# A change to a kernel

A Trainium2 kernel in raw Bass. Each change is traced through the code before it is run; then its result is given, and at the end why.

## The inputs

From the reference program:

~~~python
kernel_name = 'mk_conv_preact_d4_conv_nhwc256_r4_b1da8f'
~~~

The reference program's inputs, by name, type and shape:

~~~text
x: float32 [2, 64, 64, 64]
L0_conv_gcn_weight: float32 [256, 256]
L0_conv_gcn_bias: float32 [256]
L0_conv_gcn_qw: float32 [64, 256]
L0_conv_gcn_qb: float32 [64]
L0_conv_gcn_kw: float32 [64, 256]
L0_conv_gcn_kb: float32 [64]
L0_conv_gcn_vw: float32 [256, 256]
L0_conv_gcn_vb: float32 [256]
L0_conv_qw: float32 [64, 256]
L0_conv_qb: float32 [64]
L0_conv_kw: float32 [64, 256]
L0_conv_kb: float32 [64]
L0_conv_vw: float32 [256, 256]
L0_conv_vb: float32 [256]
L1_conv_W_in: float32 [256, 64]
L1_conv_W_conv: float32 [128, 1, 4]
L1_conv_b_conv: float32 [128]
L1_conv_W_xproj: float32 [36, 128]
L1_conv_W_dt: float32 [128, 4]
L1_conv_b_dt: float32 [128]
L1_conv_A_log: float32 [128, 16]
L1_conv_D_param: float32 [128]
L1_conv_W_out: float32 [64, 128]
L1_conv_gamma: float32 [64]
L1_conv_beta: float32 [64]
L2_conv_t_norm_w: float32 [2, 64]
L2_conv_t_Win: float32 [2, 64, 296]
L2_conv_t_Wconv: float32 [2, 160, 4]
L2_conv_t_bconv: float32 [2, 160]
L2_conv_t_dt_bias: float32 [2, 8]
L2_conv_t_A_log: float32 [2, 8]
L2_conv_t_D: float32 [2, 8]
L2_conv_t_gn_w: float32 [2, 128]
L2_conv_t_Wout: float32 [2, 128, 64]
L2_conv_b_norm_w: float32 [2, 64]
L2_conv_b_Win: float32 [2, 64, 296]
L2_conv_b_Wconv: float32 [2, 160, 4]
L2_conv_b_bconv: float32 [2, 160]
L2_conv_b_dt_bias: float32 [2, 8]
L2_conv_b_A_log: float32 [2, 8]
L2_conv_b_D: float32 [2, 8]
L2_conv_b_gn_w: float32 [2, 128]
L2_conv_b_Wout: float32 [2, 128, 64]
L3_conv_t_norm_w: float32 [2, 64]
L3_conv_t_Win: float32 [2, 64, 296]
L3_conv_t_Wconv: float32 [2, 160, 4]
L3_conv_t_bconv: float32 [2, 160]
L3_conv_t_dt_bias: float32 [2, 8]
L3_conv_t_A_log: float32 [2, 8]
L3_conv_t_D: float32 [2, 8]
L3_conv_t_gn_w: float32 [2, 128]
L3_conv_t_Wout: float32 [2, 128, 64]
L3_conv_b_norm_w: float32 [2, 64]
L3_conv_b_Win: float32 [2, 64, 296]
L3_conv_b_Wconv: float32 [2, 160, 4]
L3_conv_b_bconv: float32 [2, 160]
L3_conv_b_dt_bias: float32 [2, 8]
L3_conv_b_A_log: float32 [2, 8]
L3_conv_b_D: float32 [2, 8]
L3_conv_b_gn_w: float32 [2, 128]
L3_conv_b_Wout: float32 [2, 128, 64]
~~~

## The kernel

This version passes the check below. Parts that the changes do not touch are left out, as marked.

~~~python
from contextlib import ExitStack
import concourse.bass as bass
from concourse import mybir
F32 = mybir.dt.float32
BF16 = mybir.dt.bfloat16
ALU = mybir.AluOpType
ACT = mybir.ActivationFunctionType
AX = mybir.AxisListType
NB, L, CH = 2, 64, 64
P = NB * CH
TOK = L * L
BANK = 512
NCHUNK = TOK // BANK
NH, HP, NS = 8, 16, 16
PADL = L + 3
S1 = 16
J1 = 4
NK1 = L // J1
SEQ1 = NB * J1
LOG1P = (2.00000000788, 0.666663159351, 0.400248537234, 0.279614188352, 0.281746572615)
CONST_COLS = [("ident", 128), ("mean64", 128), ("pair", 128), ("ssum", 128), ("between", 64),
              ("span", 64), ("diag2", 64), ("stack", 64), ("maskdt", 8), ("dtrow", 2),
              ("mask16", 16), ("maskbc", 16), ("ones", 128), ("eps6", 1), ("eps6x4", 1), ("eps5", 1),
              ("interp", 512), ("wy", 64)]
CALL_COLS = [("wx", 128), ("cxa", 128), ("cxb", 128), ("wbc", 128), ("cbca", 128), ("cbcb", 128),
# ... lines 26 to 32 left out
def width(cols):
    return sum(n for _, n in cols)
def spans(cols):
    at, out = 0, {}
    for name, n in cols:
        out[name] = (at, at + n)
        at += n
    return out
def program(nc, x, consts, pool_sel, state_sel, l0w, l1w, callw, out):
    ctx = ExitStack()
    with ctx:
        sems = {}
        def sb(name, cols):
            return ctx.enter_context(nc.sbuf_tensor(name, [128, cols], F32))[:, :]
        def sg(name):
            if name not in sems:
                sems[name] = ctx.enter_context(nc.semaphore(name))
            return sems[name]
        class Order:
            def __init__(self, eng, name, base=0):
                self.eng, self.name, self.base, self.n = eng, name, base, 0
            def __call__(self, ins):
                self.n += 1
                ins.then_inc(sg(self.name), 1)
                self.eng.wait_ge(sg(self.name), self.base + self.n)
        bank = [ctx.enter_context(nc.psum_tensor(f"bank{i}", [128, BANK], F32))[:, :] for i in range(8)]
        X = sb("X", TOK)
        Y = sb("Y", TOK)
        XN = sb("XN", TOK)
        Z2 = sb("Z2", 2 * TOK)
        O = sb("O", TOK)
        SS = sb("SS", TOK)
        SQ = sb("SQ", TOK)
        cst = sb("cst", width(CONST_COLS))
        raws = [sb(f"raw{i}", width(CALL_COLS)) for i in range(2)]
        FW = sb("folded_weights", 1312)
        small = sb("small", 64)
        ring4 = sb("ring4", 4 * 512)
        work = sb("work", 6400)
        Cs, Ws, W0s, W1s = spans(CONST_COLS), spans(CALL_COLS), spans(L0_COLS), spans(L1_COLS)
        def C(name, parts=128):
            a, b = Cs[name]
            return cst[0:parts, a:b]
        ident = C("ident")
        X3, XN3, O3, SS3 = (t.rearrange("p (i j) -> p i j", j=L) for t in (X, XN, O, SS))
        Z24 = Z2.rearrange("p (h i j) -> p h i j", h=2, j=L)
        def axis(t3, direction, q, n=1):
            return t3[:, :, bass.ds(q, n)] if direction == 0 else t3[:, bass.ds(q, n), :]
        taken = [0]
        def part(cols):
            taken[0] += cols
            assert taken[0] <= 6400
            return work[:, taken[0] - cols:taken[0]]
        SA = [part(NB * L) for _ in range(2)]
        SB = [part(NB * L) for _ in range(2)]
        DTB = [part(128) for _ in range(2)]
        TX = [part(192) for _ in range(2)]
        UB = [part(64) for _ in range(2)]
        BB = [part(128) for _ in range(2)]
        C2 = [part(64) for _ in range(2)]
        DA = [part(32) for _ in range(2)]
        AM = [[part(512) for _ in range(2)] for _ in range(2)]
        GM = [part(64) for _ in range(2)]
        YZ = [part(128) for _ in range(4)]
        YQ = [part(128) for _ in range(2)]
        DK = [part(512) for _ in range(2)]
        XB = [ring4[:, 512 * r:512 * r + 256] for r in range(4)]
        X2 = [ring4[:, 512 * r + 256:512 * r + 512] for r in range(4)]
        MM = [sb(f"scores_times_decays{i}", 512) for i in range(2)]
        DT = sb("DT", 1024)
        dtw = [SS[:, 1024 * i:1024 * i + 1024] for i in range(3)]
        tz = [SQ[:, 512 * i:512 * i + 512] for i in range(2)]
        wxa, wxb = FW[:, 0:128], FW[:, 128:256]
        wbc = [FW[:, 256 + 128 * t:384 + 128 * t] for t in range(2)]
        wog = [FW[:, 512 + 128 * h:640 + 128 * h] for h in range(2)]
        Dhalf = FW[:, 768:1280]
        expA, bbc_half = FW[:, 1280:1296], FW[:, 1296:1297]
        PDT, PX, PBC = slice(0, 16), slice(16, 144), slice(144, 208)
# ... lines 111 to 117 left out
        def W0(name, parts=128):
            a, b = W0s[name]
            return w0[0:parts, a:b]
        def W1(name, parts=128):
            a, b = W1s[name]
            return w1[0:parts, a:b]
# ... lines 124 to 127 left out
        block = ctx.enter_context(nc.Block())
        def rounds(eng, mod_pre, call, mod_post):
            with eng.Fori(0, 2) as m:
                mod_pre(m)
                with eng.Fori(0, 2) as n:
                    for d in range(2):
                        call(m, n, d, eng.snap(m * 4 + n * 2 + d))
                mod_post(m)
        def tiles(eng, c, first, last, step, lead=0):
            T0 = eng.snap(c * L)
            for tau in range(first, 8):
                step(tau, T0, tau)
            with eng.Fori(0, 14 - lead) as it:
                q0 = eng.snap(it * 4)
                T = eng.snap(T0 + q0)
                for u in range(4):
                    step(u + 8, T, None, q0)
            for tau in range(L - 4 * lead, last):
                step(tau, T0, tau)
        def part_of(known, offset):
            return known is None or 0 <= known + offset < L
        def later(known, offset, k):
            return known is None or known + offset >= k
        def y_value(m, n, d):
            return m * 5 + n * 2 + d + 1
        @block.sync
        def _(sp):
            sp.dma_start(cst, consts).then_inc(sg("constants_loaded"), 16)
# ... lines 156 to 164 left out
            with sp.Fori(0, 3) as r:
                for d in range(2):
                    sp.wait_ge(sg(f"block_done{d}"), r + 1)
                    sp.dma_start(raws[d], callw[bass.ds(r * 2 + d + 2, 1)].rearrange("a p n -> p (a n)")).then_inc(
                        sg(f"block_weights_loaded{d}"), 16)
            for b in range(NB):
# ... lines 171 to 179 left out
        def _(pe):
            mm, tr = nc.tensor.matmul, nc.tensor.transpose
            def groupnorm(g):
                pe.wait_ge(sg("gn_sum"), g + 1)
                mm(bank[7][:, 0:1], C("pair"), small[:, 0:1], start=True, stop=True).then_inc(sg("gn_mean"), 1)
                pe.wait_ge(sg("gn_square"), g + 1)
                mm(bank[7][:, 8:9], C("pair"), small[:, 2:3], start=True, stop=True).then_inc(sg("gn_var"), 1)
            def turn_in():
                pe.wait_ge(sg("constants_loaded"), 16)
                pe.wait_ge(sg("x_loaded"), 32)
                for k in range(8):
                    for t in range(4):
                        a = BANK * k + 128 * t
                        last = tr(bank[k][:, 128 * t:128 * t + 128], O[:, a:a + 128], ident)
                    last.then_inc(sg("in_turned"), 1)
            def turn_out():
                pe.wait_ge(sg("x_final"), 1)
                for k in range(8):
                    for t in range(4):
                        a = BANK * k + 128 * t
                        last = tr(bank[k][:, 128 * t:128 * t + 128], X[:, a:a + 128], ident)
                    last.then_inc(sg("out_in_psum"), 1)
            def stage0():
                def need(name):
                    pe.wait_ge(sg("stage0_dve"), DVE0.index(name) + 1)
                def done(ins):
                    ins.then_inc(sg("stage0_pe"), 1)
# ... lines 207 to 314 left out
            def call(m, n, d, c):
                raw = raws[d]
                def W(name):
                    a, b = Ws[name]
                    return raw[:, a:b]
# ... lines 320 to 327 left out
                for hq in range(2):
                    for g in range(4):
                        if d == 0:
                            cols = XN3[:, 16 * g:16 * g + 16, 32 * hq:32 * hq + 32].rearrange("p i j -> p j i")
                        else:
                            cols = XN3[:, 32 * hq:32 * hq + 32, 16 * g:16 * g + 16]
                        last = mm(bank[4 + hq][32 * g:32 * g + 32, :], W("wdt"), cols, start=True, stop=True,
                                  tile_position=(0, 32 * g))
                last.then_inc(sg("dt_psum"), 1)
                for ch in range(NCHUNK):
                    for hd in range(2):
                        i = 2 * ch + hd
                        if i >= 2:
                            pe.wait_ge(sg("z_ready"), c * 16 + i - 1)
                        mm(bank[6 + i % 2], W(f"wz{hd}"), XN[:, BANK * ch:BANK * ch + BANK], start=True,
                           stop=True).then_inc(sg("z_psum"), 1)
                pe.wait_ge(sg("folded"), c + 1)
                pe.wait_ge(sg("dt_added"), c + 1)
                pe.wait_ge(sg("z_ready"), c * 16 + 16)
                def step(tau, T, known, q0=None):
                    if part_of(known, 0):
                        p = tau % 2
                        pe.wait_ge(sg("staged_straight"), T + (tau + 1))
                        pe.wait_ge(sg("staged_shifted"), T + (tau + 1))
                        if later(known, 0, 2):
                            pe.wait_ge(sg("x_ready"), T + (tau - 1))
                            pe.wait_ge(sg("bc_ready"), T + (tau - 1))
                            pe.wait_ge(sg("a_ready"), T + (tau - 1))
                        mm(bank[p][:, 0:144], DTB[p], W("seldt_bx"), start=True, stop=False, skip_group_check=True)
                        mm(bank[p][:, PX], SA[p], wxa, start=False, stop=False, skip_group_check=True)
                        mm(bank[p][:, PX], SB[p], wxb, start=False, stop=True, skip_group_check=True)
                        for t, src in ((0, SA[p]), (1, SB[p])):
                            for j in range(4):
                                last = mm(bank[p][32 * j:32 * j + 32, PBC], wbc[t][:, 32 * j:32 * j + 32],
# ... lines 362 to 364 left out
                    if part_of(known, -1):
# ... lines 366 to 376 left out
                        if later(known, -1, 2):
                            pe.wait_ge(sg("gated"), T + (tau - 2))
                        for j in range(4):
                            last = mm(bank[4 + p][32 * j:32 * j + 32, 128:192], BB[p][:, 32 * j:32 * j + 32], C2[p], start=True, stop=True,
                                      tile_position=(0, 32 * j), skip_group_check=True)
                        last.then_inc(sg("scored"), 1)
                    if part_of(known, -2):
                        p, r = (tau - 2) % 2, (tau - 2) % 4
                        y = bank[4 + p][:, 0:128]
                        pe.wait_ge(sg("xb_ready"), T + (tau - 1))
                        pe.wait_ge(sg("mixed"), T + (tau - 1))
                        for hd in range(2):
                            for xs, by, first_ in ((X2[r], Dhalf, True), (XB[r], MM[p], False)):
                                for h4 in range(4):
                                    h = 4 * hd + h4
                                    last = mm(y[32 * h4:32 * h4 + 32, 64 * hd:64 * hd + 64],
                                              xs[:, 32 * h:32 * h + 32], by[:, 64 * h:64 * h + 64],
                                              start=first_, stop=not first_, tile_position=(0, 32 * h4),
                                              skip_group_check=True)
                        last.then_inc(sg("y_psum"), 1)
                    if part_of(known, -4):
                        p = tau % 2
                        pe.wait_ge(sg("gated_squared"), T + (tau - 3))
                        if later(known, -4, 2):
                            pe.wait_ge(sg("tile_stored"), T + (tau - 5))
                        for at, ws_, src in ((0, wog, YZ[tau % 4]), (64, [C("ssum")] * 2, YQ[p])):
                            for hd, w_ in enumerate(ws_):
                                for j in range(4):
                                    last = mm(bank[6 + p][32 * j:32 * j + 32, at:at + 64],
                                              w_[:, 32 * j:32 * j + 32], src[:, 64 * hd:64 * hd + 64],
                                              start=(hd == 0), stop=(hd == 1), tile_position=(0, 32 * j),
                                              skip_group_check=True)
                        last.then_inc(sg("out_psum"), 1)
                tiles(pe, c, 0, L + 4, step)
            turn_in()
            groupnorm(0)
            stage0()
            groupnorm(1)
            stage1()
            rounds(pe, lambda m: groupnorm(m + 2), call, lambda m: None)
            turn_out()
        @block.scalar
        def _(act):
            A = nc.scalar.activation
            def groupnorm(g):
                act.wait_ge(sg("gn_centre"), g + 1)
                A(SQ, X, ACT.Square, bias=small[:, 1:2], accum_out=small[:, 2:3]).then_inc(sg("gn_square"), 1)
                act.wait_ge(sg("gn_var"), g + 1)
                A(small[:, 3:4], bank[7][:, 8:9], ACT.Ln, bias=C("eps5")).then_inc(sg("gn_log"), 1)
                act.wait_ge(sg("gn_log"), g + 1)
                A(small[:, 4:5], small[:, 3:4], ACT.Exp, scale=-0.5).then_inc(sg("gn_scale"), 1)
            def softplus_exp(prefix, v, w, base):
                act.wait_ge(sg(prefix + "_added"), base + 1)
                A(w, v, ACT.Abs).then_inc(sg(prefix + "_abs"), 1)
                act.wait_ge(sg(prefix + "_abs"), base + 1)
                A(w, w, ACT.Exp, scale=-1.0).then_inc(sg(prefix + "_exp"), 1)
            act.wait_ge(sg("constants_loaded"), 16)
            for k in range(1, 8, 2):
                act.wait_ge(sg("in_turned"), k + 1)
                A(X[:, BANK * k:BANK * k + BANK], bank[k], ACT.Copy).then_inc(sg("x_placed"), 1)
            groupnorm(0)
            act.wait_ge(sg("stage0_dve"), DVE0.index("neg") + 1)
            A(SQ[0:16, 1344:1360], SQ[0:16, 1344:1360], ACT.Exp, bias=small[0:16, 9:10],
              accum_out=small[0:16, 10:11]).then_inc(sg("stage0_act"), 1)
            act.wait_ge(sg("stage0_dve"), DVE0.index("neg2") + 1)
            A(SQ[:, 1856:1872], SQ[:, 1856:1872], ACT.Exp, bias=small[:, 13:14],
              accum_out=small[:, 14:15]).then_inc(sg("stage0_act"), 1)
            groupnorm(1)
            act.wait_ge(sg("stage1_weights_loaded"), 32)
            negA, hb = small[:, 32:48], small[:, 48:49]
            act.wait_ge(sg("s1_alog"), 1)
            A(negA, negA, ACT.Exp).then_inc(sg("s1_expA"), 1)
            act.wait_ge(sg("s1_consts"), 1)
            t, dt = SQ[:, 1536:2048], SQ[:, 3584:4096]
            w0_, w1_, w2_ = SS[:, 0:512], SS[:, 512:1024], SS[:, 1024:1536]
            dA = [SS[:, 2048 + 512 * i:2560 + 512 * i].rearrange("p (s l) -> p s l", l=L) for i in range(2)]
            with act.Fori(0, NK1) as k:
                act.wait_ge(sg("s1_front"), k + 1)
                A(t, bank[0], ACT.Tanh, bias=hb, scale=0.5).then_inc(sg("s1_tanh"), 1)
                A(w0_, bank[1], ACT.Tanh, scale=0.5).then_inc(sg("s1_tanhz"), 1)
                act.wait_ge(sg("s1_mid"), k + 1)
                A(parts[32:64, :], mid[0:32, :], ACT.Copy).then_inc(sg("s1_split_mid"), 1)
                act.wait_ge(sg("s1_z"), k + 1)
                softplus_exp("s1dt", dt, w0_, k)
                act.wait_ge(sg("s1dt_ready"), k + 1)
                s0 = act.snap(k * S1)
                for s in range(S1):
                    if s >= 2:
                        act.wait_ge(sg("s1_h"), s0 + (s - 1))
                    A(dA[s % 2][:, :, 1:L], dt.rearrange("p (s l) -> p s l", l=L)[:, :, 1:L], ACT.Exp,
                      scale=negA[:, s:s + 1]).then_inc(sg("s1_dA"), 1)
                act.wait_ge(sg("s1_out"), k + 1)
                A(O3[:, :, bass.ds(k * J1, J1)].rearrange("p i j -> p j i"),
                  bank[2][:, 0:256].rearrange("p (j i) -> p j i", i=L), ACT.Copy).then_inc(sg("s1_stored"), 1)
            act.wait_ge(sg("ln_centred"), NCHUNK)
            A(SQ, O, ACT.Square).then_inc(sg("ln_square"), 1)
            for ch in range(NCHUNK):
                act.wait_ge(sg("ln_var"), ch + 1)
                A(SS[:, BANK * ch:BANK * ch + BANK], bank[6 + ch % 2], ACT.Ln, bias=C("eps5")).then_inc(
                    sg("ln_log"), 1)
            act.wait_ge(sg("ln_log"), NCHUNK)
            A(SS, SS, ACT.Exp, scale=-0.5).then_inc(sg("ln_scale"), 1)
            def call(m, n, d, c):
                raw = raws[d]
                act.wait_ge(sg(f"block_weights_loaded{d}"), (m * 2 + n) * 16 + 16)
                act.wait_ge(sg("y_ready"), y_value(m, n, d))
                def W(name):
                    a, b = Ws[name]
                    return raw[:, a:b]
                A(expA, W("alog"), ACT.Exp).then_inc(sg("expA_ready"), 1)
                A(SQ, Y, ACT.Square).then_inc(sg("squared"), 1)
                for ch in range(NCHUNK):
                    act.wait_ge(sg("norm_ms"), c * 8 + (ch + 1))
                    A(O[:, BANK * ch:BANK * ch + BANK], bank[6 + ch % 2], ACT.Ln, bias=C("eps6")).then_inc(
                        sg("norm_log"), 1)
                act.wait_ge(sg("norm_log"), c * 8 + 8)
                A(O, O, ACT.Exp, scale=-0.5).then_inc(sg("norm_scale"), 1)
                softplus_exp("dt", DT, dtw[0], c)
                for i in range(16):
                    act.wait_ge(sg("z_psum"), c * 16 + (i + 1))
                    if i >= 2:
                        act.wait_ge(sg("z_ready"), c * 16 + (i - 1))
                    A(tz[i % 2], bank[6 + i % 2], ACT.Tanh, scale=0.5).then_inc(sg("z_tanh"), 1)
                act.wait_ge(sg("normed"), c + 1)
                act.wait_ge(sg("folded"), c + 1)
                act.wait_ge(sg("zeroed"), 1)
                def stage(t, T, q, free):
                    if free:
                        act.wait_ge(sg("projected"), T + (t - 1))
                    s = SA[t % 2]
                    src = axis(XN3, d, q).rearrange("p i j -> p (i j)")
                    A(s[0:64, 0:L], src[0:64, :], ACT.Copy)
                    A(s[64:128, L + 1:2 * L], src[64:128, 0:L - 1], ACT.Copy).then_inc(sg("staged_own"), 1)
                def step(tau, T, known, q0=None):
                    if part_of(known, 0):
                        p = tau % 2
                        act.wait_ge(sg("projected"), T + (tau + 1))
                        if later(known, 0, 2):
                            act.wait_ge(sg("x_ready"), T + (tau - 1))
                            act.wait_ge(sg("bc_ready"), T + (tau - 1))
                        A(TX[p][:, 128:192], bank[p][:, PBC], ACT.Tanh, bias=bbc_half, scale=0.5)
                        A(UB[p], bank[p][:, PBC], ACT.Identity, bias=W("bbc"))
                        A(TX[p][:, 0:128], bank[p][:, PX], ACT.Tanh, scale=0.5).then_inc(sg("tanh_ready"), 1)
                    if part_of(known, 1):
                        q = (q0 + (tau + 1)) if known is None else tau + 1
                        stage(tau + 1, T, q, later(known, 1, 2))
                    if part_of(known, -1):
                        p = (tau - 1) % 2
                        act.wait_ge(sg("decay_logs"), T + tau)
                        if later(known, -1, 2):
                            act.wait_ge(sg("mixed"), T + (tau - 2))
                        A(DK[p], bank[2 + p], ACT.Exp).then_inc(sg("decay_ready"), 1)
                    if part_of(known, -3):
                        act.wait_ge(sg("gated"), T + (tau - 2))
                        if later(known, -3, 2):
                            act.wait_ge(sg("out_psum"), T + (tau - 4))
                        A(YQ[(tau - 3) % 2], YZ[(tau - 3) % 4], ACT.Square).then_inc(sg("gated_squared"), 1)
                    if part_of(known, -5):
                        p = (tau - 5) % 2
                        q = (q0 + (tau - 5)) if known is None else tau - 5
                        act.wait_ge(sg("out_psum"), T + (tau - 4))
                        src = bank[6 + p][:, 0:128].rearrange("p (k l) -> p k l", k=2)
                        if d == 0:
                            A(O3[:, :, bass.ds(q, 1)], src[:, 0, :].unsqueeze(2), ACT.Copy)
                            A(SS3[:, :, bass.ds(q, 1)], src[:, 1, :].unsqueeze(2), ACT.Copy).then_inc(
                                sg("tile_stored"), 1)
                        else:
                            A(O3[:, bass.ds(q, 1), :], src[:, 0, :].unsqueeze(1), ACT.Copy)
                            A(SS3[:, bass.ds(q, 1), :], src[:, 1, :].unsqueeze(1), ACT.Copy).then_inc(
                                sg("tile_stored"), 1)
                tiles(act, c, -1, L + 5, step, lead=1)
                act.wait_ge(sg("tile_stored"), c * L + L)
                A(SS, SS, ACT.Ln, bias=C("eps6x4")).then_inc(sg("gate_log"), 1)
                act.wait_ge(sg("gate_log"), c + 1)
                A(SS, SS, ACT.Exp, scale=-0.5).then_inc(sg("gate_scale"), 1)
            rounds(act, lambda m: groupnorm(m + 2), call, lambda m: None)
            for k in range(1, 8, 2):
                act.wait_ge(sg("out_in_psum"), k + 1)
                A(O[:, BANK * k:BANK * k + BANK], bank[k], ACT.Copy).then_inc(sg("out_turned"), 1)
        @block.gpsimd
        def _(pool):
            g = nc.gpsimd
            pool.wait_ge(sg("constants_loaded"), 16)
            hc = [Y[:, 512 * i:512 * i + 512] for i in range(2)]
            acc = Y[:, 1024:1536]
            with pool.Fori(0, NK1) as k:
                s0 = pool.snap(k * S1)
                for s in range(S1):
                    pool.wait_ge(sg("s1_hc"), s0 + (s + 1))
# ... lines 566 to 575 left out
            def call(m, n, d, c):
# ... lines 577 to 579 left out
                def stage(t, T, q, free):
                    p = t % 2
                    if free:
                        pool.wait_ge(sg("projected"), T + (t - 1))
                    pool.wait_ge(sg("staged_own"), T + (t + 1))
                    pool.wait_ge(sg("staged_shifted"), T + (t + 1))
                    a, later_ = (x_[p].rearrange("p (b l) -> p b l", l=L) for x_ in (SA, SB))
                    g.tensor_tensor(later_[:, :, 2:L], a[:, :, 0:L - 2],
                                    C("ones")[:, 0:1].unsqueeze(2).broadcast_to([128, 2, L - 2]), ALU.mult)
                    dtq = DT.rearrange("p (q l) -> p q l", l=16)[:, bass.ds(q, 1), :]
                    g.tensor_tensor(DTB[p].rearrange("p (k l) -> p k l", l=16), dtq.broadcast_to([128, 8, 16]),
                                    C("maskdt").unsqueeze(2).broadcast_to([128, 8, 16]), ALU.mult).then_inc(
                        sg("staged_straight"), 1)
                def step(tau, T, known, q0=None):
                    if part_of(known, 1):
                        q = (q0 + (tau + 1)) if known is None else tau + 1
                        stage(tau + 1, T, q, later(known, 1, 2))
                    if part_of(known, 0):
                        p, r = tau % 2, tau % 4
                        pool.wait_ge(sg("a_ready"), T + (tau + 1))
                        if later(known, 0, 2):
                            pool.wait_ge(sg("decay_logs"), T + (tau - 1))
                        g.tensor_tensor(AM[p][1].rearrange("p (h l) -> p h l", l=L),
                                        DA[p][:, 0:16].rearrange("p (h b) -> p h b", b=2)[:, :, 1:2].broadcast_to(
                                            [128, 8, L]),
                                        C("span").unsqueeze(1).broadcast_to([128, 8, L]), ALU.mult).then_inc(
                            sg("am1_ready"), 1)
                        pool.wait_ge(sg("x_ready"), T + (tau + 1))
                        if later(known, 0, 4):
                            pool.wait_ge(sg("y_psum"), T + (tau - 3))
                        g.tensor_tensor(XB[r].rearrange("p (n e) -> p n e", e=HP),
                                        X2[r].rearrange("p (n e) -> p n e", e=HP),
                                        DA[p][:, 16:32].unsqueeze(2).broadcast_to([128, 16, HP]),
                                        ALU.mult).then_inc(sg("xb_ready"), 1)
# ... lines 614 to 616 left out
        def _(dve):
            v = nc.vector
            for k in range(0, 8, 2):
                dve.wait_ge(sg("in_turned"), k + 1)
                v.tensor_copy(X[:, BANK * k:BANK * k + BANK], bank[k]).then_inc(sg("x_placed"), 1)
            dve.wait_ge(sg("x_placed"), 8)
            def groupnorm(g, dst, ready):
                v.tensor_reduce(small[:, 0:1], X, AX.X, ALU.add).then_inc(sg("gn_sum"), 1)
                dve.wait_ge(sg("gn_mean"), g + 1)
                v.tensor_scalar(small[:, 1:2], bank[7][:, 0:1], -1.0, None, ALU.mult).then_inc(sg("gn_centre"), 1)
                dve.wait_ge(sg("gn_scale"), g + 1)
                v.tensor_scalar(dst, X, small[:, 1:2], small[:, 4:5], ALU.add, ALU.mult).then_inc(sg(ready), 1)
            groupnorm(0, XN, "xn0")
            n0 = [0]
            def done(ins, name):
                assert DVE0[n0[0]] == name
                n0[0] += 1
                ins.then_inc(sg("stage0_dve"), 1)
            def pe_did(name):
                dve.wait_ge(sg("stage0_pe"), PE0.index(name) + 1)
            def did(name):
                dve.wait_ge(sg("stage0_dve"), DVE0.index(name) + 1)
# ... lines 639 to 650 left out
            done(v.tensor_scalar(SQ[0:64, 1328:1344], bank[1][0:64, 16:32], W0("gkb", 64), None, ALU.add), "qk")
            def softmax(tile, src, mask, cols, names):
                parts = tile.shape[0]
                mx, ng, sm, rc = (small[0:parts, cols + i:cols + i + 1] for i in range(4))
                done(v.tensor_tensor(tile, src, mask, ALU.add), names[0])
                did(names[0])
                order(v.tensor_reduce(mx, tile, AX.X, ALU.max))
                done(v.tensor_scalar(ng, mx, -1.0, None, ALU.mult), names[1])
                dve.wait_ge(sg("stage0_act"), ACT0.index(names[3]) + 1)
                order(v.reciprocal(rc, sm))
                done(v.tensor_scalar(tile, tile, rc, None, ALU.mult), names[2])
# ... lines 662 to 690 left out
            Z = SS[:, 0:1024].rearrange("p (i h) -> p i h", h=16)
            D = SS[:, 1024:2048].rearrange("p (i h) -> p i h", h=16)
# ... lines 693 to 736 left out
            order(v.tensor_scalar(hb, W1("bconv"), 0.5, None, ALU.mult))
            v.tensor_scalar(small[:, 49:50], hb, 1.0, None, ALU.mult).then_inc(sg("s1_consts"), 1)
            def softplus(prefix, base, x, e, r, y, ready, order):
                dve.wait_ge(sg(prefix + "_exp"), base + 1)
                order(v.tensor_scalar(r, e, 2.0, None, ALU.add))
                order(v.reciprocal(r, r))
                order(v.tensor_tensor(r, r, e, ALU.mult))
                order(v.tensor_tensor(y, r, r, ALU.mult))
                order(v.tensor_scalar(e, y, LOG1P[4], None, ALU.mult))
                for i in (3, 2, 1):
                    order(v.scalar_tensor_tensor(e, e, LOG1P[i], y, ALU.add, ALU.mult))
                order(v.scalar_tensor_tensor(e, e, LOG1P[0], r, ALU.add, ALU.mult))
                v.scalar_tensor_tensor(x, x, 0.0, e, ALU.max, ALU.add).then_inc(sg(ready), 1)
# ... lines 750 to 810 left out
            def call(m, n, d, c):
                raw = raws[d]
                def W(name):
                    a, b = Ws[name]
                    return raw[:, a:b]
# ... lines 816 to 819 left out
                for tp, cw in ((0, "cbca"), (1, "cbcb")):
                    v.tensor_tensor(wbc[tp], W("wbc"), W(cw), ALU.mult)
                for hd in range(2):
                    v.tensor_scalar(wog[hd], W(f"wo{hd}"), W("gnw")[:, hd:hd + 1], None, ALU.mult)
                v.tensor_scalar(bbc_half, W("bbc"), 0.5, None, ALU.mult)
                v.scalar_tensor_tensor(Dhalf.rearrange("p (h l) -> p h l", l=L),
                                       W("dh").unsqueeze(2).broadcast_to([128, 8, L]), 0.5,
                                       C("stack").unsqueeze(1).broadcast_to([128, 8, L]), ALU.mult,
                                       ALU.mult).then_inc(sg("folded"), 1)
                dve.wait_ge(sg("norm_scale"), c + 1)
                dve.wait_ge(sg("y_ready"), y_value(m, n, d))
                v.scalar_tensor_tensor(XN, Y, W("nw"), O, ALU.mult, ALU.mult).then_inc(sg("normed"), 1)
                dve.wait_ge(sg("dt_psum"), c + 1)
                for hq in range(2):
                    last = v.tensor_scalar(DT[:, 512 * hq:512 * hq + 512], bank[4 + hq], W("bdt"), None, ALU.add)
                last.then_inc(sg("dt_added"), 1)
                order = Order(dve, "block_order", dve.snap(c * 10))
                softplus("dt", c, DT, dtw[0], dtw[1], dtw[2], "dt_positive", order)
                dve.wait_ge(sg("dt_positive"), c + 1)
                v.tensor_scalar(DT, DT, C("dtrow")[:, 0:1], C("dtrow")[:, 1:2], ALU.mult, ALU.add).then_inc(
                    sg("dt_ready"), 1)
                dve.wait_ge(sg("normed"), c + 1)
                for i in range(16):
                    ch, hd = i // 2, i % 2
                    dve.wait_ge(sg("z_tanh"), c * 16 + (i + 1))
                    v.scalar_tensor_tensor(Z2[:, TOK * hd + BANK * ch:TOK * hd + BANK * ch + BANK], tz[i % 2], 1.0,
                                           bank[6 + i % 2], ALU.add, ALU.mult).then_inc(sg("z_ready"), 1)
                dve.wait_ge(sg("expA_ready"), c + 1)
                dve.wait_ge(sg("z_ready"), c * 16 + 16)
                def stage(t, T, q, free):
                    if free:
                        dve.wait_ge(sg("projected"), T + (t - 1))
                    s = SA[t % 2]
                    src = axis(XN3, d, q).rearrange("p i j -> p (i j)")
                    v.tensor_copy(s[64:128, 1:L], src[0:64, 0:L - 1])
                    v.tensor_copy(s[0:64, L:2 * L], src[64:128, :]).then_inc(sg("staged_shifted"), 1)
                def step(tau, T, known, q0=None):
                    if part_of(known, 1):
                        q = (q0 + (tau + 1)) if known is None else tau + 1
                        stage(tau + 1, T, q, later(known, 1, 2))
                    if part_of(known, 0):
                        p, r = tau % 2, tau % 4
                        dve.wait_ge(sg("tanh_ready"), T + (tau + 1))
                        if later(known, 0, 2):
                            dve.wait_ge(sg("am1_ready"), T + (tau - 1))
                            dve.wait_ge(sg("am0_ready"), T + (tau - 1))
                            dve.wait_ge(sg("xb_ready"), T + (tau - 1))
                        v.tensor_scalar(DA[p][:, 16:32], bank[p][:, PDT], 0.125, None, ALU.mult)
                        v.scalar_tensor_tensor(DA[p][:, 0:16], bank[p][:, PDT], -1.0, expA, ALU.mult,
                                               ALU.mult).then_inc(sg("a_ready"), 1)
                        if later(known, 0, 4):
                            dve.wait_ge(sg("y_psum"), T + (tau - 3))
                        for b in range(NB):
# ... lines 873 to 888 left out
                        v.tensor_tensor(AM[p][0].rearrange("p (h l) -> p h l", l=L),
                                        DA[p][:, 0:16].rearrange("p (h b) -> p h b", b=2)[:, :, 0:1].broadcast_to(
                                            [128, 8, L]),
                                        C("span").unsqueeze(1).broadcast_to([128, 8, L]), ALU.mult).then_inc(
                            sg("am0_ready"), 1)
                    if part_of(known, -1):
# ... lines 895 to 899 left out
                        dve.wait_ge(sg("decay_ready"), T + tau)
                        if later(known, -1, 2):
                            dve.wait_ge(sg("y_psum"), T + (tau - 2))
                        v.tensor_tensor(MM[p].rearrange("p (h l) -> p h l", l=L),
                                        DK[p].rearrange("p (h l) -> p h l", l=L),
                                        GM[p].unsqueeze(1).broadcast_to([128, 8, L]), ALU.mult).then_inc(
                            sg("mixed"), 1)
                    if part_of(known, -2):
                        p = (tau - 2) % 2
                        q = (q0 + (tau - 2)) if known is None else tau - 2
                        dve.wait_ge(sg("y_psum"), T + (tau - 1))
                        if later(known, -2, 4):
                            dve.wait_ge(sg("out_psum"), T + (tau - 5))
                        z = Z24[:, :, :, bass.ds(q, 1)] if d == 0 else Z24[:, :, bass.ds(q, 1), :]
                        z = z.rearrange("p h i j -> p h (i j)")
                        v.tensor_tensor(YZ[(tau - 2) % 4].rearrange("p (h l) -> p h l", l=L),
                                        bank[4 + p][:, 0:128].rearrange("p (h l) -> p h l", l=L), z,
                                        ALU.mult).then_inc(sg("gated"), 1)
                tiles(dve, c, -1, L + 2, step, lead=1)
                dve.wait_ge(sg("gate_scale"), c + 1)
                order(v.tensor_tensor(O, O, SS, ALU.mult))
                v.tensor_tensor(Y, Y, O, ALU.add).then_inc(sg("y_ready"), 1)
                dve.wait_ge(sg("y_ready"), y_value(m, n, d) + 1)
                v.tensor_copy(small[:, 60:61], small[:, 60:61]).then_inc(sg(f"block_done{d}"), 1)
            def entry(m):
                groupnorm(m + 2, Y, "y_ready")
            def leave(m):
                v.tensor_tensor(X, X, Y, ALU.add).then_inc(sg("x_added"), 1)
                dve.wait_ge(sg("x_added"), m + 1)
            v.memset(small[:, 60:61], 0.0)
            rounds(dve, entry, call, leave)
            v.tensor_copy(small[:, 61:62], X[:, 0:1]).then_inc(sg("x_final"), 1)
            for k in range(0, 8, 2):
                dve.wait_ge(sg("out_in_psum"), k + 1)
                v.tensor_copy(O[:, BANK * k:BANK * k + BANK], bank[k]).then_inc(sg("out_turned"), 1)
def _constants():
    import numpy as np
# ... lines 937 to 983 left out
def _pack(cols, given):
    import numpy as np
    out = np.zeros((128, width(cols)), np.float32)
    at = spans(cols)
    for name, a in given.items():
        lo, hi = at[name]
        a = np.asarray(a)
        a = a[:, None] if a.ndim == 1 else a
        out[0:a.shape[0], lo:hi] = a
    return out
def _halves(wt):
    import numpy as np
    return np.concatenate([wt[0:128], wt[128:256]], axis=1)
def _stage0(w):
    g = {}
    for short, name in (("gq", "gcn_qw"), ("gk", "gcn_kw"), ("gv", "gcn_vw"), ("q", "qw"), ("k", "kw"), ("v", "vw")):
        g[short] = _halves(w[name].T)
    g["gw"] = _halves(w["gcn_weight"])
    g["gb"] = w["gcn_bias"].reshape(2, 128).T
    g["gvb"] = w["gcn_vb"].reshape(2, 128).T
    g["gqb"], g["gkb"], g["qb"], g["kb"] = w["gcn_qb"], w["gcn_kb"], w["qb"], w["kb"]
    g["vb"] = w["vb"][None, :]
    return _pack(L0_COLS, g)
# ... lines 1007 to 1031 left out
    def pair(k0, k1, row):
        return np.concatenate([np.broadcast_to(row[k0], (64, row.shape[1])),
                               np.broadcast_to(row[k1], (64, row.shape[1]))])
# ... lines 1035 to 1051 left out
    for hd in range(2):
# ... lines 1053 to 1069 left out
def kernel(**inputs):
# ... lines 1071 to 1085 left out
    args = [nc.dram_tensor(k, v.shape, mybir.dt.float32, kind="ExternalInput").ap() for k, v in arrays.items()]
    out = nc.dram_tensor("out", (2, 64, 64, 64), mybir.dt.float32, kind="ExternalOutput").ap()
# ... lines 1088 to 1091 left out
~~~

## The check

Each version is built for the chip and then run in the instruction-level simulator with its race detector on. The run must end, and the outputs must be finite and agree with the reference within bounds. A version can fail by a data race, a semaphore race, a deadlock, NaN or inf, wrong values, a read of memory that it has not written, or a refusal by the build. The simulator fills memory that was never written with NaN and refuses most reads of bytes that still belong to an earlier tile. The race detector takes semaphore waits and drains, with what follows from them, as order. Queue order serves between TensorE's matmuls and transposes, except in the row-tile case below; on another engine it does not order a compute instruction's write after an earlier compute instruction's read, whatever the distance. It also counts as data races, when nothing orders them, two engines on one PSUM bank and 32-partition quadrant, reads included; two matmuls from different row tiles of one tiling mode into one bank and quadrant; and two Pool instructions in which different Q7 cores both read or both write the same 16 partitions, the cores being counted from each operand's start partition. A wait on an engine's compute instruction covers its earlier compute instructions. Most reads of SBUF or PSUM bytes last written under another tensor's name are refused, padding included.

## Change 1, to the kernel above

~~~diff
--- before.py
+++ after.py
@@ -11,6 +11,7 @@
 TOK = L * L
 BANK = 512
 NCHUNK = TOK // BANK
+NGROUP = L // 8
 NH, HP, NS = 8, 16, 16
 PADL = L + 3
 S1 = 16
@@ -74,10 +75,16 @@
             a, b = Cs[name]
             return cst[0:parts, a:b]
         ident = C("ident")
-        X3, XN3, O3, SS3 = (t.rearrange("p (i j) -> p i j", j=L) for t in (X, XN, O, SS))
+        X3, XN3, O3, Y3 = (t.rearrange("p (i j) -> p i j", j=L) for t in (X, XN, O, Y))
         Z24 = Z2.rearrange("p (h i j) -> p h i j", h=2, j=L)
-        def axis(t3, direction, q, n=1):
-            return t3[:, :, bass.ds(q, n)] if direction == 0 else t3[:, bass.ds(q, n), :]
+        def axis(t3, direction, q):
+            return t3[:, :, bass.ds(q, 1)] if direction == 0 else t3[:, bass.ds(q, 1), :]
+        def axis_group(t3, direction, q):
+            if direction == 0:
+                return t3[:, :, bass.ds(q, 8)], lambda t: t.rearrange("p (i j) -> p i j", j=8)
+            return t3[:, bass.ds(q, 8), :], lambda t: t.rearrange("p (i j) -> p i j", j=L)
+        squares = [SQ[:, BANK * h:BANK * h + BANK] for h in range(2)]
+        gate, grown = SS[:, 0:BANK], O[:, 0:BANK]
         taken = [0]
         def part(cols):
             taken[0] += cols
@@ -93,8 +100,6 @@
         DA = [part(32) for _ in range(2)]
         AM = [[part(512) for _ in range(2)] for _ in range(2)]
         GM = [part(64) for _ in range(2)]
-        YZ = [part(128) for _ in range(4)]
-        YQ = [part(128) for _ in range(2)]
         DK = [part(512) for _ in range(2)]
         XB = [ring4[:, 512 * r:512 * r + 256] for r in range(4)]
         X2 = [ring4[:, 512 * r + 256:512 * r + 512] for r in range(4)]
@@ -135,15 +140,20 @@
                 mod_post(m)
         def tiles(eng, c, first, last, step, lead=0):
             T0 = eng.snap(c * L)
+            G0 = eng.snap(c * NGROUP)
             for tau in range(first, 8):
-                step(tau, T0, tau)
-            with eng.Fori(0, 14 - lead) as it:
-                q0 = eng.snap(it * 4)
+                step(tau, T0, tau, None, G0)
+            with eng.Fori(0, 7 - lead) as it:
+                q0 = eng.snap(it * 8)
                 T = eng.snap(T0 + q0)
-                for u in range(4):
-                    step(u + 8, T, None, q0)
-            for tau in range(L - 4 * lead, last):
-                step(tau, T0, tau)
+                G = eng.snap(G0 + it)
+                for u in range(8):
+                    step(u + 8, T, None, q0, G)
+            for tau in range(L - 8 * lead, last):
+                step(tau, T0, tau, None, G0)
+        def group(tau, q0, at):
+            q = tau - at - 8
+            return (tau >= 8 and tau % 8 == at), (q if q0 is None else q0 + q)
         def part_of(known, offset):
             return known is None or 0 <= known + offset < L
         def later(known, offset, k):
@@ -344,7 +354,7 @@
                 pe.wait_ge(sg("folded"), c + 1)
                 pe.wait_ge(sg("dt_added"), c + 1)
                 pe.wait_ge(sg("z_ready"), c * 16 + 16)
-                def step(tau, T, known, q0=None):
+                def step(tau, T, known, q0, G):
                     if part_of(known, 0):
                         p = tau % 2
                         pe.wait_ge(sg("staged_straight"), T + (tau + 1))
@@ -394,20 +404,21 @@
                                               start=first_, stop=not first_, tile_position=(0, 32 * h4),
                                               skip_group_check=True)
                         last.then_inc(sg("y_psum"), 1)
-                    if part_of(known, -4):
-                        p = tau % 2
-                        pe.wait_ge(sg("gated_squared"), T + (tau - 3))
-                        if later(known, -4, 2):
-                            pe.wait_ge(sg("tile_stored"), T + (tau - 5))
-                        for at, ws_, src in ((0, wog, YZ[tau % 4]), (64, [C("ssum")] * 2, YQ[p])):
-                            for hd, w_ in enumerate(ws_):
-                                for j in range(4):
-                                    last = mm(bank[6 + p][32 * j:32 * j + 32, at:at + 64],
-                                              w_[:, 32 * j:32 * j + 32], src[:, 64 * hd:64 * hd + 64],
-                                              start=(hd == 0), stop=(hd == 1), tile_position=(0, 32 * j),
-                                              skip_group_check=True)
-                        last.then_inc(sg("out_psum"), 1)
-                tiles(pe, c, 0, L + 4, step)
+                    for hd in range(2):
+                        now, q = group(tau, q0, 2 + hd)
+                        if now:
+                            pe.wait_ge(sg("gated"), T + (tau - 2 - hd))
+                            last = mm(bank[6], wog[hd], axis_group(Z24[:, hd], d, q)[0], start=(hd == 0),
+                                      stop=(hd == 1))
+                            if hd == 1:
+                                last.then_inc(sg("out_psum"), 1)
+                        now, _ = group(tau, q0, 4 + hd)
+                        if now:
+                            pe.wait_ge(sg("gated_squared"), G + (tau // 8))
+                            last = mm(bank[7], C("ssum"), squares[hd], start=(hd == 0), stop=(hd == 1))
+                            if hd == 1:
+                                last.then_inc(sg("squares_psum"), 1)
+                tiles(pe, c, 0, L + 8, step)
             turn_in()
             groupnorm(0)
             stage0()
@@ -507,7 +518,7 @@
                     src = axis(XN3, d, q).rearrange("p i j -> p (i j)")
                     A(s[0:64, 0:L], src[0:64, :], ACT.Copy)
                     A(s[64:128, L + 1:2 * L], src[64:128, 0:L - 1], ACT.Copy).then_inc(sg("staged_own"), 1)
-                def step(tau, T, known, q0=None):
+                def step(tau, T, known, q0, G):
                     if part_of(known, 0):
                         p = tau % 2
                         act.wait_ge(sg("projected"), T + (tau + 1))
@@ -526,29 +537,20 @@
                         if later(known, -1, 2):
                             act.wait_ge(sg("mixed"), T + (tau - 2))
                         A(DK[p], bank[2 + p], ACT.Exp).then_inc(sg("decay_ready"), 1)
-                    if part_of(known, -3):
+                    now, q = group(tau, q0, 2)
+                    if now:
                         act.wait_ge(sg("gated"), T + (tau - 2))
-                        if later(known, -3, 2):
-                            act.wait_ge(sg("out_psum"), T + (tau - 4))
-                        A(YQ[(tau - 3) % 2], YZ[(tau - 3) % 4], ACT.Square).then_inc(sg("gated_squared"), 1)
-                    if part_of(known, -5):
-                        p = (tau - 5) % 2
-                        q = (q0 + (tau - 5)) if known is None else tau - 5
-                        act.wait_ge(sg("out_psum"), T + (tau - 4))
-                        src = bank[6 + p][:, 0:128].rearrange("p (k l) -> p k l", k=2)
-                        if d == 0:
-                            A(O3[:, :, bass.ds(q, 1)], src[:, 0, :].unsqueeze(2), ACT.Copy)
-                            A(SS3[:, :, bass.ds(q, 1)], src[:, 1, :].unsqueeze(2), ACT.Copy).then_inc(
-                                sg("tile_stored"), 1)
-                        else:
-                            A(O3[:, bass.ds(q, 1), :], src[:, 0, :].unsqueeze(1), ACT.Copy)
-                            A(SS3[:, bass.ds(q, 1), :], src[:, 1, :].unsqueeze(1), ACT.Copy).then_inc(
-                                sg("tile_stored"), 1)
-                tiles(act, c, -1, L + 5, step, lead=1)
-                act.wait_ge(sg("tile_stored"), c * L + L)
-                A(SS, SS, ACT.Ln, bias=C("eps6x4")).then_inc(sg("gate_log"), 1)
-                act.wait_ge(sg("gate_log"), c + 1)
-                A(SS, SS, ACT.Exp, scale=-0.5).then_inc(sg("gate_scale"), 1)
+                        for hd in range(2):
+                            src, like = axis_group(Z24[:, hd], d, q)
+                            last = A(like(squares[hd]), src, ACT.Square)
+                        last.then_inc(sg("gated_squared"), 1)
+                    now, q = group(tau, q0, 6)
+                    if now:
+                        act.wait_ge(sg("squares_psum"), G + (tau // 8))
+                        A(gate, bank[7], ACT.Ln, bias=C("eps6x4")).then_inc(sg("gate_log"), 1)
+                        act.wait_ge(sg("gate_log"), G + (tau // 8))
+                        A(gate, gate, ACT.Exp, scale=-0.5).then_inc(sg("gate_scale"), 1)
+                tiles(act, c, -1, L + 8, step, lead=1)
             rounds(act, lambda m: groupnorm(m + 2), call, lambda m: None)
             for k in range(1, 8, 2):
                 act.wait_ge(sg("out_in_psum"), k + 1)
@@ -590,7 +592,7 @@
                     g.tensor_tensor(DTB[p].rearrange("p (k l) -> p k l", l=16), dtq.broadcast_to([128, 8, 16]),
                                     C("maskdt").unsqueeze(2).broadcast_to([128, 8, 16]), ALU.mult).then_inc(
                         sg("staged_straight"), 1)
-                def step(tau, T, known, q0=None):
+                def step(tau, T, known, q0, G):
                     if part_of(known, 1):
                         q = (q0 + (tau + 1)) if known is None else tau + 1
                         stage(tau + 1, T, q, later(known, 1, 2))
@@ -833,7 +835,7 @@
                 for hq in range(2):
                     last = v.tensor_scalar(DT[:, 512 * hq:512 * hq + 512], bank[4 + hq], W("bdt"), None, ALU.add)
                 last.then_inc(sg("dt_added"), 1)
-                order = Order(dve, "block_order", dve.snap(c * 10))
+                order = Order(dve, "block_order", dve.snap(c * 9))
                 softplus("dt", c, DT, dtw[0], dtw[1], dtw[2], "dt_positive", order)
                 dve.wait_ge(sg("dt_positive"), c + 1)
                 v.tensor_scalar(DT, DT, C("dtrow")[:, 0:1], C("dtrow")[:, 1:2], ALU.mult, ALU.add).then_inc(
@@ -853,7 +855,7 @@
                     src = axis(XN3, d, q).rearrange("p i j -> p (i j)")
                     v.tensor_copy(s[64:128, 1:L], src[0:64, 0:L - 1])
                     v.tensor_copy(s[0:64, L:2 * L], src[64:128, :]).then_inc(sg("staged_shifted"), 1)
-                def step(tau, T, known, q0=None):
+                def step(tau, T, known, q0, G):
                     if part_of(known, 1):
                         q = (q0 + (tau + 1)) if known is None else tau + 1
                         stage(tau + 1, T, q, later(known, 1, 2))
@@ -908,17 +910,22 @@
                         p = (tau - 2) % 2
                         q = (q0 + (tau - 2)) if known is None else tau - 2
                         dve.wait_ge(sg("y_psum"), T + (tau - 1))
-                        if later(known, -2, 4):
-                            dve.wait_ge(sg("out_psum"), T + (tau - 5))
                         z = Z24[:, :, :, bass.ds(q, 1)] if d == 0 else Z24[:, :, bass.ds(q, 1), :]
                         z = z.rearrange("p h i j -> p h (i j)")
-                        v.tensor_tensor(YZ[(tau - 2) % 4].rearrange("p (h l) -> p h l", l=L),
+                        v.tensor_tensor(z,
                                         bank[4 + p][:, 0:128].rearrange("p (h l) -> p h l", l=L), z,
                                         ALU.mult).then_inc(sg("gated"), 1)
-                tiles(dve, c, -1, L + 2, step, lead=1)
-                dve.wait_ge(sg("gate_scale"), c + 1)
-                order(v.tensor_tensor(O, O, SS, ALU.mult))
-                v.tensor_tensor(Y, Y, O, ALU.add).then_inc(sg("y_ready"), 1)
+                    now, q = group(tau, q0, 7)
+                    if now:
+                        dve.wait_ge(sg("out_psum"), G + (tau // 8))
+                        dve.wait_ge(sg("gate_scale"), G + (tau // 8))
+                        v.tensor_tensor(grown, bank[6], gate, ALU.mult).then_inc(sg("scaled"), 1)
+                        dve.wait_ge(sg("scaled"), G + (tau // 8))
+                        yq, like = axis_group(Y3, d, q)
+                        v.tensor_tensor(yq, yq, like(grown), ALU.add).then_inc(sg("grown"), 1)
+                tiles(dve, c, -1, L + 8, step, lead=1)
+                dve.wait_ge(sg("grown"), c * NGROUP + NGROUP)
+                v.tensor_copy(small[:, 62:63], small[:, 60:61]).then_inc(sg("y_ready"), 1)
                 dve.wait_ge(sg("y_ready"), y_value(m, n, d) + 1)
                 v.tensor_copy(small[:, 60:61], small[:, 60:61]).then_inc(sg(f"block_done{d}"), 1)
             def entry(m):
~~~

### Trace

1. Hunks in diff order.
 - `NGROUP = 8`.
 - `SS3` gives way to `Y3`; `axis` loses `n`. New `axis_group` returns 512 columns plus a matching view. New names: `squares` = SQ 0:1024, `gate` = SS 0:512, `grown` = O 0:512.
 - `YZ`, `YQ` are dropped.
 - `tiles` unrolls 8 tiles per trip, with a group base `G`. `group(tau, q0, at)` is new.
 - PE: the out matmul goes to bank 6 at phases 2 and 3, the square sums to bank 7 at phases 4 and 5.
 - ACT: squares at phase 2, Ln and Exp of `gate` at phase 6.
 - Pool: step signature only.
 - DVE: Order base `c * 9`; the gated product is written in place in Z2; phase 7 does the scale and the add into Y; `y_ready` moves to a copy of `small`.

2. Does the `tiles` count still cover every tau? PE (lead 0): 0..7, then 7 trips with q0 = 0..48 (8..63), then 64..71. ACT and DVE (lead 1): -1..7, 6 trips (8..55), then 56..71. In the loop the part at offset +1 reaches q0+16 = 56 at most, so no tile is missed. q0 is a multiple of 8, so `tau % 2`, `% 4` and `% 8` name the true slot. Pool's `tiles` call is left out; its step takes the five arguments passed.

3. `group`: trip it, u = at gives tau = 8+at, q = q0+0 = 8·it. Known tau = 64+at gives q = 56; tau = 56+at gives 48. tau = -1 has phase 7 but `tau >= 8` blocks it. Group number: in the loop `G + 1` = G0+it+1; in the tail tau//8 is 7 or 8, so G0+7 or G0+8. Each of `out_psum`, `gated_squared`, `squares_psum`, `gate_log`, `gate_scale`, `scaled` and `grown` rises once per group, 8 per call, and G0 = 8c. The values agree in every call.

4. Are all 8 tiles present when PE reads Z2? At tau = 10, `gated` is awaited at T0+8, tiles 0..7; at tau = 11, `tau - 2 - 1` is again 8. At tau = 66 it is 64. DVE makes tile 7 gated at its step 9. ACT's phase 2 has the same wait. RAW on the in-place product is therefore ordered for both readers.

5. Shapes. Direction 0: `Z24[:, hd]` sliced is [128,64,8], moving 512 columns; `like` on `squares`, `grown` uses j=8, column i·8+j. Direction 1: [128,8,64] with j=64. bank 6, bank 7, `gate` and `grown` share the order, and `Y3` is cut with the same q. A 3-D moving operand into a 2-D bank already occurs with `cols`. One output is 512 fp32, one bank, which is the limit the Trainium skill's PSUM page gives.

6. Does the arithmetic stay the same? Earlier `w_[:, 32j:32j+32]` went to output partitions 32j; the whole `wog[hd]` and `ssum` give the same rows at once. Ln with eps6x4, Exp -0.5, product, add to Y are elementwise, so doing them by group changes nothing.

7. PSUM. Bank 6's group is open from phase 2 to 3, bank 7's from 4 to 5. The printed matmuls in between target banks p and 4+p, and the decay logs that ACT reads are in banks 2+p, so no other `first_mm` clears the bits. Could PE rewrite bank 6 while DVE reads it? The next write, tau = 18, waits `gated` ≥ T0+16, made at DVE step 17, after the `scaled` of step 15. That is covered. Bank 7: the write at tau = 20 waits `gated_squared` of group 2, an ACT instruction after the Ln of tau = 14.

8. Across calls: DVE waits `out_psum`, `gate_scale`, `scaled`, `grown` before `y_ready`. ACT's `squared` waits `y_ready`. The first norm matmul is in left-out lines; it consumes SQ, whose writer is that ACT instruction. In `groupnorm` and `turn_out` the PE waits on DVE's `gn_sum` and `x_final`, both after those waits. Banks 6 and 7 are free by then. At the start, `z_ready` c·16+16 closes the earlier use of both banks.

9. `squares` overlays `tz`. DVE's last `tz` read precedes `z_ready`, and ACT's first square follows `gated`. The next group's squares at tau = 18 follow ACT's own wait on `squares_psum` at tau = 14, so PE's reads are over.

10. `gate` overlays `dtw[0]`: its last reader is the softplus end, `dt_positive`, which DVE awaits before any `gated`. Ln for group 2 at tau = 22 against DVE's read at 15: ACT waited at tau = 18 on a `gated` later than that read. Exp in place waits `gate_log`.

11. `grown` on DVE: write at tau = 23 after the add's read at 15. Queue order does not order these. `gate_scale` of group 2 leads back through `squares_psum`, `gated_squared` and `gated` ≥ T0+16, a DVE instruction after the add. So the write is ordered. The first write to O against the `normed` read: DVE waited `normed`. The next call's Ln into O comes after ACT's `y_ready` wait.

12. Does anyone read Y during the call? The printed readers are SQ's Square and `XN`, both finished before the tiles; stages read XN3. Consecutive adds touch different columns, and the wait on `grown` c·8+8 precedes `y_ready`.

13. The removed wait `out_psum` T+(tau-5) guarded `YZ`. Z2 has one place per tile, so nothing is reused within the call. The next call rewrites Z2 after DVE has waited `out_psum` and `gate_scale`, whose chain covers the ACT square reads. While group 0 is read, DVE writes other columns of Z2; in direction 0 these interleave, but the bytes differ.

14. Deadlock? ACT at tau = 14 waits `squares_psum` from PE step 13; ACT had already awaited PE's projection of step 14, which PE issues after step 13. DVE at 15 waits ACT step 14, but `tanh_ready` of step 15 comes later still. PE at 12 waits ACT's step 10. ACT at 10 waits DVE's step 9, which needs ACT step 9 and PE step 9 only. No wait points forward. The tail at 66..71 runs in the same order, and 71 lies inside L+8.

15. Order base: softplus makes 5 + 3 + 1 = 9 calls, and the tenth (`O, O, SS`) is gone, so 9 per call is exact. `y_ready` still rises once per call, so `y_value` holds.

16. `small[:, 62:63]` is written by the copy; its source column 60 is memset before the rounds, and `gn_mean` lies between. The block_done copy waits `y_ready` +1. `scaled` has one PSUM input, and all new operands start at partition 0. `raws` and `wog` are reloaded only after `block_done` or `out_psum`, with all readers covered.

17. Weighing: no fault is established. The riskiest new access is the reuse of `grown` and of bank 6 without a direct wait; `pe.wait_ge(sg("gated"), T + (tau - 2 - hd))` and the `gate_scale` chain close both. The interleaved in-place writes to Z2 are disjoint by bytes. Remaining risk lies in left-out lines that might still use a removed name or an old count. The forecast is a pass.

Verdict before the run: it passes the check (chance of passing: 84 in 100).

### Result

The version passed the check.

## Why change 1 passed

A near version deadlocked:

~~~text
DeadlockException: Deadlock detected!
simulate(): machine quiescent with 10 timeline(s) still parked — deadlock:
  Core 0: DVE waits for an instruction of its own.
  The program has branches, so an instruction said to be still to come may never run.
  Core 0: DVE is stuck at I-6165 (Reciprocal, kernel.py:744): block_order (Sem206) is 10 and must be >= 11. DVE I-5184 (TensorScalarPtr, kernel.py:743) adds 1 on each pass of its loop, and DVE is stuck in that loop at I-6165; 17 more instructions would add to it.
[cut]
~~~

From that version to this one:

~~~diff
--- before.py
+++ after.py
@@ -836,5 +836,5 @@
                     last = v.tensor_scalar(DT[:, 512 * hq:512 * hq + 512], bank[4 + hq], W("bdt"), None, ALU.add)
                 last.then_inc(sg("dt_added"), 1)
-                order = Order(dve, "block_order", dve.snap(c * 10))
+                order = Order(dve, "block_order", dve.snap(c * 9))
                 softplus("dt", c, DT, dtw[0], dtw[1], dtw[2], "dt_positive", order)
                 dve.wait_ge(sg("dt_positive"), c + 1)
~~~

The easiest break is the `block_order` count. `Order.__call__` raises the semaphore by 1 per instruction and waits for `self.base + self.n`. So each call's base must equal the increments that earlier calls really made.

In `softplus`, `order` runs 4 times before `e, y, LOG1P[4]`, once there, 3 times in the loop and once after it: 9. The tenth was `order(v.tensor_tensor(O, O, SS, ALU.mult))`, which the change removes, since the scaling is now done per group under `scaled` and `grown`. `dve.snap(c * 9)` therefore matches.

The near version kept `c * 10`. Call 0 leaves the semaphore at 9. In call 1 the base is 10; the first ordered instruction, the add of 2.0, brings it to 10, and the wait asks for 11. The message says exactly that: `block_order` is 10 and must be >= 11, held at the Reciprocal, the next `order` instruction. The 17 increments still listed sit behind that wait on DVE itself.

The rule comes from the code's `Order` class and the message. The passing kernel before the change was protected by its tenth ordered instruction. The group accesses hold through `pe.wait_ge(sg("gated"), T + (tau - 2 - hd))` and the waits on `out_psum` and `gate_scale`.

The trace in hindsight. The forecast was right. Step 15 decided it: 5 + 3 + 1 = 9, with the tenth ordered instruction gone, recounts correctly, and it is the very count on which the near version fails. Step 14 is false in one word: DVE's step 9 does not need ACT and PE "only", since its waits on `am1_ready` and `xb_ready` at `T + (tau - 1)` also need Pool's step 7. Those waits point backward too, so the conclusion stands. 

Recounted: 7 trips or 6 trips of 8 tiles, group numbers 1 to 8 per call, `gated` at T0+8, T0+16 and T0+64. Step 8 rested partly on left-out norm matmul lines, and step 2 on Pool's left-out `tiles` call. The pass settles, for the simulator, the doubt about left-out uses of removed names or old counts. Behaviour on the chip is not run.

To carry over. When a change removes or adds an instruction passed through a counting helper such as `Order`, recount the increments per call and compare them with the multiplier in the helper's base, tracing the second call rather than the first.
